# A change to a kernel

A Trainium2 kernel in raw Bass. Each change is traced through the code before it is run; then its result is given, and at the end why.

## The inputs

From the reference program:

~~~python
kernel_name = 'mk_sandwich_d1_jaxref_r4_7f2b18'
~~~

The reference program's inputs, by name, type and shape:

~~~text
L0_attn_x: float32 [16, 1024, 256]
L0_attn_w_qkv: float32 [256, 768]
L0_attn_w_proj: float32 [256, 256]
L0_ffn_W_base: float32 [256, 256]
L0_ffn_b_base: float32 [256]
L0_ffn_Wd1: float32 [8, 256, 64]
L0_ffn_bd1: float32 [8, 64]
L0_ffn_Wd2: float32 [8, 64, 256]
L0_ffn_bd2: float32 [8, 256]
L0_ffn_Wa_down: float32 [8, 256, 64]
L0_ffn_ba_down: float32 [8, 64]
L0_ffn_Wa_up: float32 [8, 64, 256]
L0_ffn_ba_up: float32 [8, 256]
~~~

## The kernel

This version passes the check below. Parts that the changes do not touch are left out, as marked.

~~~python
from contextlib import ExitStack
import concourse.bass as bass
from concourse import mybir
F32 = mybir.dt.float32
F16 = mybir.dt.float16
U32 = mybir.dt.uint32
ALU = mybir.AluOpType
ACT = mybir.ActivationFunctionType
AX = mybir.AxisListType
class Signal:
    def __init__(self, sem, per_batch, unit=1):
        self.sem, self.per_batch, self.unit = sem, per_batch, unit
    def at(self, batch, events):
        return (batch * self.per_batch + events) * self.unit
def first(batch):
    return isinstance(batch, int) and batch == 0
def sandwich_kernel(nc, x, w_qkv, w_proj, W_base, b_base, Wd1, bd1, Wd2, bd2, Wa_down, ba_down, Wa_up, ba_up, out):
    B, N, C = x.shape
    P = 128
    T = N // P
    KC = C // P
    HEADS, M = 16, 64
# ... lines 23 to 25 left out
    NE, _, HID = Wd1.shape
    EP = NE // 2
    EH = NE * HID
    HALF = N // 2
# ... lines 30 to 41 left out
    with ctx:
        def sb(name, shape, dt=F32):
            return ctx.enter_context(nc.sbuf_tensor(name, shape, dt))
# ... lines 45 to 47 left out
        ident = sb("ident", [P, P], F16)
# ... lines 49 to 64 left out
        wqkv = sb("wqkv", [P, 2, KC, 3 * C], F16)
# ... lines 66 to 116 left out
        X = sb("X", [P, PAIRS, XA])
        T1 = sb("T1", [P, PAIRS, XA])
        K2Tc = T1[:, :, :].rearrange("p a n -> p (a n)")[:, 0:PAIRS * M].rearrange("p (a m) -> p a m", a=PAIRS)
        G7 = sb("G7", [P, PAIRS, M])
        Bc = sb("Bc", [P, PAIRS, M])
        Wt = sb("Wt", [P, 2, P])
        u325 = sb("u325", [P, PAIRS, D])
        Z = sb("Z", [P, 3, PAIRS, D])
        Yblk = sb("Yblk", [P, PAIRS, HD2])
        dmaxb = Wt[0:PAIRS, 0, :].rearrange("p (j m) -> p j m", j=2)
        x16 = sb("x16", [P, T, 2, C], F16)
        x2T = sb("x2T", [P, T, 2, KC, P], F16)
        H = sb("H", [P, 2, T, EH], F16)
        xsum = sb("xsum", [P, KC])
        acc = sb("acc", [P, EP])
        accx = sb("accx", [P, EP, 2])
        x2c = sb("x2c", [P, 2, T])
        x2col = sb("x2col", [P, 2])
        negl = sb("negl", [1, NE])
        top8 = sb("top8", [1, 8])
        idx8 = sb("idx8", [1, 8], U32)
        dsel = sb("dsel", [P, 2, KC, HID], F16)
        usel = sb("usel", [HID + 1, C])
        bsel = sb("bsel", [HID, 1])
        hid = sb("hid", [HID + 1, N])
        ringA = [ctx.enter_context(nc.psum_tensor(f"ringA{i}", [P, 512], F32)) for i in range(3)]
        ringF = [ctx.enter_context(nc.psum_tensor(f"ringF{i}", [P, 512], F32)) for i in range(2)]
        NS = [ctx.enter_context(nc.psum_tensor(f"NS{i}", [P, 512], F32)) for i in range(2)]
# ... lines 145 to 153 stand in the diff
        USES_A += [("s1", k) for k in range(8)] + [("ss", 1)] + [("s1", k) for k in range(8, 16)]
        USES_A += [("pr", 0), ("pr", 1), ("pl", 0), ("pr", 2), ("pr", 3)]
        AHEAD = ("pl",)
        USES_F = ([("xs", 0)] + [("h", k) for k in range(T)] + [("gr", k) for k in range(EP)] + [("ls", 0)]
                  + [("dn", k) for k in range(2)] + [("ff", k) for k in range(4)])
        USES_F += [("pad", 0)] * (len(USES_F) % 2)
        USES_A += [("pad", 0)] * (-len(USES_A) % 3)
        kinds = {}
        for kind, k in USES_A + USES_F + [("sv", 3), ("ss", 3)]:
            kinds[kind] = max(kinds.get(kind, 0), k + 1)
        full = {kind: sig("full_" + kind, n) for kind, n in kinds.items()}
        freed = {kind: sig("freed_" + kind, n) for kind, n in kinds.items()}
        def bank(kind, k):
            if (kind, k) in USES_A:
                return ringA[USES_A.index((kind, k)) % 3]
            if kind == "sv":
                return (NS[0], NS[1], NS[0], KV)[k]
            if kind == "ss" and k != 1:
                return (KV, None, KV, NS[1])[k]
            return ringF[USES_F.index((kind, k)) % 2]
        def last_reader(b, kind, k):
            uses, n = (USES_A, 3) if (kind, k) in USES_A else (USES_F, 2)
            at = uses.index((kind, k))
            if kind in AHEAD:
                b = b - 1
            if at < n:
                b, at = b - 1, max(u for u in range(len(uses)) if u % n == at) + n
            last = isinstance(b, int) and b == B - 1
# ... lines 182 to 204 left out
        xt_in = sig("x_transposed", 2, 16)
# ... lines 206 to 240 left out
        x2hi = sig("x2hi", 2)
# ... lines 242 to 297 left out
        def _(sp):
# ... lines 299 to 313 left out
            def first_transposes():
                for g in range(2):
                    sp.wait_ge(xlo.sem, xlo.at(0, g + 1))
                    sp.dma_start_transpose(xT[:, 4 * g:4 * g + 4, :, :, :].rearrange("p t a k n -> p (t a k) n"),
                                           xin16[:, 4 * g:4 * g + 4, :].rearrange("p t c -> p (t c)")).then_inc(xt_in.sem, 16)
# ... lines 319 to 324 left out
            def residual(b):
                if not first(b):
# ... lines 327 to 335 left out
            def transposes(b):
                if not first(b):
                    sp.wait_ge(full["pk"].sem, full["pk"].at(b - 1, 8))
                    sp.sem_inc(s_apart, 1)
                    sp.wait_ge(full["pv"].sem, full["pv"].at(b - 1, 4))
                    sp.sem_inc(s_apart, 1)
                for g in range(2):
                    sp.wait_ge(xlo.sem, xlo.at(b, g + 1))
                    sp.sem_inc(s_apart, 1)
                    sp.dma_start_transpose(xT[:, 4 * g:4 * g + 4, :, :, :].rearrange("p t a k n -> p (t a k) n"),
                                           xin16[:, 4 * g:4 * g + 4, :].rearrange("p t c -> p (t c)")).then_inc(xt_in.sem, 16)
# ... lines 347 to 355 left out
            def fold_rows3(b):
                sp.wait_ge(freed["f3"].sem, freed["f3"].at(b, 1))
# ... lines 358 to 360 left out
            def body(b, more):
                if more:
                    sp.wait_ge(full["pl"].sem, full["pl"].at(b, 1))
                    sp.sem_inc(s_apart, 1)
                    sp.wait_ge(xt_in.sem, xt_in.at(b, 2))
                    sp.sem_inc(s_apart, 1)
                    sp.dma_start(xin[:, :, :], tok(x[b + 1, :, :])).then_inc(x_in.sem, 16)
                for j in range(4):
                    if j == 2:
                        if not first(b):
# ... lines 371 to 374 left out
                    sp.wait_ge(freed["pk"].sem, freed["pk"].at(b, 2 * j + 2))
                    sp.sem_inc(s_apart, 1)
                    S = KS if j < 2 else QS
                    for q in range(4):
                        if j == 2 and q == 2 and not first(b):
# ... lines 380 to 388 left out
                if not first(b):
# ... lines 390 to 393 left out
            for b in range(2, B - 1):
                body(b, True)
            body(B - 1, False)
            transposes2(B - 1)
            store(B - 1)
            sp.wait_ge(y_out.sem, y_out.at(B - 1, 1))
        @block.gpsimd
        def _(pool):
# ... lines 402 to 479 left out
            def norm1(b):
                inverse_std(b, 0, eps_ln)
                for g in range(2):
# ... lines 483 to 487 left out
                    else:
                        if not first(b):
# ... lines 490 to 503 left out
            def values16(b):
                for k in range(4):
                    rows = slice(2 * k, 2 * k + 2)
                    pool.wait_ge(freed["pv"].sem, freed["pv"].at(b, k + 1))
                    pool.sem_inc(s_apart, 1)
                    if k == 0 and not first(b):
# ... lines 510 to 524 left out
            def norm2(b):
                inverse_std(b, 2, eps_ln)
                if not first(b):
# ... lines 528 to 531 left out
                for g in range(2):
                    pool.wait_ge(x2hi.sem, x2hi.at(b, g + 1))
# ... lines 534 to 545 left out
            def body(b, more):
                if not first(b):
# ... lines 548 to 552 left out
                if first(b):
# ... lines 554 to 561 left out
            for b in range(2, B - 1):
                body(b, True)
            body(B - 1, False)
            norm2(B - 1)
            ffn_residual(B - 1)
        @block.scalar
        def _(act):
# ... lines 569 to 581 left out
            def staged(b, js):
                for j in js:
                    if j >= 2:
                        act.wait_ge(stk[j - 2].sem, stk[j - 2].at(b, 12))
                    for h in range(2):
                        k = 2 * j + h
                        A(stage[:, j % 2, 0, h * HALF:(h + 1) * HALF], take(b, "pk", k)[:, :], ACT.Copy)\
                            .then_inc(pk_hi.sem, 1)
# ... lines 590 to 606 left out
            def values(b, ks):
                for k in ks:
                    A(V[:, 2 * k:2 * k + 2, :, :], take(b, "pv", k)[:, :].rearrange("p (t a d) -> p t a d", t=2, a=PAIRS),
                      ACT.Copy).then_inc(freed["pv"].sem, 1)
# ... lines 611 to 613 left out
            def kernel2_transposed(b):
                act.wait_ge(k2t_full.sem, k2t_full.at(b, 2))
                for q in range(2):
                    A(K2Tc[:, 4 * q:4 * q + 4, :], NS[0][:, 4 * M * q:4 * M * (q + 1)].rearrange("p (a m) -> p a m", a=4), ACT.Copy)\
                        .then_inc(k2t_blk.sem, 1)
            def fold_rows3(b):
                A(F3T[:, :], take(b, "f3", 0)[0:2 * PAIRS, :].bitcast(F16)[:, 0:P], ACT.Copy).then_inc(freed["f3"].sem, 1)
            def fold_rows1(b):
                A(F1T, take(b, "f1", 0)[0:4 * PAIRS, :].bitcast(F16), ACT.Copy).then_inc(freed["f1"].sem, 1)
            def exp3(b, k):
# ... lines 624 to 630 left out
                elif k == 0 and not first(b):
# ... lines 632 to 641 left out
            def ns_copy(b, k):
                for q in range(2):
                    act.wait_ge(ns_b.sem, ns_b.at(b, 2 * k + q + 1))
                    A(T1[:, 4 * q:4 * q + 4, :], NS[q][:, 0:4 * XA].rearrange("p (a n) -> p a n", a=4), ACT.Copy)\
# ... lines 646 to 650 left out
            def halves2(b, groups):
                if not first(b):
                    act.wait_ge(full["gr"].sem, full["gr"].at(b - 1, EP))
                for g in groups:
                    act.wait_ge(xn2.sem, xn2.at(b, 4 * g + 4))
                    A(x16[:, 4 * g:4 * g + 4, 0, :], yout[:, 4 * g:4 * g + 4, :], ACT.Copy).then_inc(x2hi.sem, 1)
# ... lines 657 to 664 left out
                    A(hid[0:HID, k * HALF:(k + 1) * HALF], take(b, "dn", k)[0:HID, :], ACT.Relu,
                      scale=scale_w[0:HID, 3:4], bias=bsel[:, 0:1]).then_inc(freed["dn"].sem, 1)
            def ffn_out(b, k):
                A(yout[:, 2 * k:2 * k + 2, :], take(b, "ff", k)[:, :].rearrange("p (t c) -> p t c", t=2), ACT.Copy)\
                    .then_inc(freed["ff"].sem, 1)
            def ffn_reduction():
                act.wait_ge(s_set.sem, DVE_FFN_SCALES)
                act.wait_ge(s_setp.sem, POOL_CONSTS)
                for e in range(2):
                    rows = slice(e * HID, (e + 1) * HID)
                    for q in range(EP):
                        ins = A(rcol[rows, q:q + 1], ringF[1][rows, q * NE + 2 * q + e:q * NE + 2 * q + e + 1], ACT.Copy)
                ins.then_inc(s_red.sem, 1)
                for e in range(2):
                    rows = slice(e * HID, (e + 1) * HID)
                    blocks = ringF[0][rows, :].rearrange("p (q n) -> p q n", q=EP)[:, :, e * HID:(e + 1) * HID]
                    A(R2[rows, :, e * HID:(e + 1) * HID], blocks, ACT.Identity, scale=hid_sc[rows, 0:1])
                    A(R2[rows, :, P + C + e * HID:P + C + (e + 1) * HID], blocks, ACT.Identity, scale=hid_sc[rows, 3:4])
                act.wait_ge(s_red.sem, 1)
                A(rcol[:, :], rcol[:, :], ACT.Identity, scale=hid_sc[:, 2:3]).then_inc(s_red.sem, 1)
                act.wait_ge(s_red.sem, 2)
                for q in range(EP):
                    ins = A(R2[:, q, P:P + C], f_w2[:, q, :], ACT.Identity, scale=hid_sc[:, 1:2], bias=rcol[:, q:q + 1])
                ins.then_inc(s_red.sem, 1)
            def body(b, more):
                ffn = not first(b)
                staged(b, (0, 1))
                landmarks(b)
# ... lines 693 to 704 stand in the diff
                fold_rows3(b)
                kernel2_exp(b)
                if ffn:
                    for t in (1, 2, 3):
                        hidden(b - 1, t)
                for k in range(16):
                    exp3(b, k)
                    if k == 6:
                        kernel2_transposed(b)
                    if ffn and k in (1, 3, 5, 7):
                        hidden(b - 1, 4 + k // 2)
                fold_rows1(b)
                for k in range(5):
                    ns_copy(b, k)
                    if ffn and k == 4:
                        adapter(b - 1)
                    if first(b) and k == 0:
                        act.wait_ge(s_setpe.sem, 1)
                        for c in range(KC):
                            A(f_w2T[:, c, :, :], ringF[c][:, :].rearrange("p (q n) -> p q n", q=EP), ACT.Copy).then_inc(s_w2t.sem, 1)
                    if 1 <= k < 4:
                        exp1(b, 2 * k - 2)
                        exp1(b, 2 * k - 1)
                    if k == 3:
                        exp1(b, 6)
                        exp1(b, 7)
                    if more and 1 <= k < 3:
                        halves1(b + 1, (k - 1,))
# ... lines 733 to 735 left out
                if first(b):
# ... lines 737 to 747 left out
            for b in range(2, B - 1):
                body(b, True)
            body(B - 1, False)
            halves2(B - 1, (0, 1))
            sums2(B - 1)
            for t in range(T):
                hidden(B - 1, t)
            adapter(B - 1)
            for k in range(4):
                ffn_out(B - 1, k)
        @block.tensor
        def _(pe):
            MM = nc.tensor.matmul
            TR = nc.tensor.transpose
            made = [0]
            def ffn_weights(part):
# ... lines 764 to 770 left out
                elif part == 1:
                    pe.wait_ge(s_w2t.sem, 2)
                    for k in range(KC):
                        MM(ringF[0][:, :], onesm, f_d1[:, k, :], start=k == 0, stop=False)
                    MM(ringF[0][:, :], neg1, f_b1, start=False, stop=True)
# ... lines 776 to 778 left out
                    for k in range(KC):
                        MM(ringF[1][:, C:2 * C], onesm, f_base[:, k, :], start=k == 0, stop=k == KC - 1)
                    for e in range(NE):
                        for k in range(KC):
                            ins = MM(ringF[1][0:HID, 32 + e:33 + e], f_dn[:, k, e * HID:(e + 1) * HID], onesf[:, 0:1],
                                     start=k == 0, stop=k == KC - 1)
                    ins.then_inc(s_setpe.sem, 1)
                elif part == 2:
                    pe.wait_ge(s_set.sem, DVE_FFN_SUMS)
                    for q in range(EP):
                        for k in range(KC):
                            MM(ringF[0][:, q * P:(q + 1) * P], f_w2T[:, k, q, :], f_w2T[:, k, q, :], start=k == 0, stop=k == KC - 1)
                    for q in range(EP):
                        for k in range(KC):
                            MM(ringF[1][:, q * NE:(q + 1) * NE], f_w2T[:, k, q, :], b2T[:, k, :], start=k == 0, stop=k == KC - 1)
                    pe.wait_ge(s_set.sem, DVE_FFN_MAX)
                    TR(ringF[1][0:4, P:2 * P], amax[:, 0:4], identf[:, :])
                    for k in range(KC):
                        ins = MM(ringF[1][0:1, 64:64 + NE], onesf[:, 0:1], b2s[:, k, :], start=k == 0, stop=k == KC - 1)
                    ins.then_inc(s_setpe.sem, 1)
                elif part == 3:
                    pe.wait_ge(s_set.sem, DVE_FFN_ROWS)
                    MM(ringF[1][:, 80:84], mxb, identf[0:4, 0:4], start=True, stop=True).then_inc(s_setpe.sem, 1)
            pe.wait_ge(s_set.sem, DVE_QKV_MAX)
            TR(ringF[0][0:4, 0:P], amax[:, 0:4], identf[:, :]).then_inc(s_qkvpe.sem, 1)
            pe.wait_ge(s_set.sem, DVE_QKV_ROWS)
            MM(ringF[1][:, 80:84], mxb, identf[0:4, 0:4], start=True, stop=True).then_inc(s_qkvpe.sem, 1)
            PASSES = ((0, 0), (1, 0), (0, 1))
            def three(dst, left, right):
                n = 0
                for k in range(KC):
                    for a, c in PASSES:
                        ins = MM(dst, left(a, k), right(c, k), start=n == 0, stop=n == 3 * KC - 1)
                        n += 1
                return ins
            def done(ins, kind):
                ins.then_inc(full[kind].sem, 1)
            def get(b, kind, k):
                reader, batch, events = last_reader(b, kind, k)
# ... lines 818 to 823 stand in the diff
                ps = get(b, "pl", 0)
                for k in range(KC):
                    for t in range(T):
                        for h in range(2):
                            ins = MM(ps[:, k * M + 8 * t:k * M + 8 * t + 8],
                                     xin16[:, t, h * C + k * P:h * C + (k + 1) * P], pool16[:, :],
                                     start=h == 0, stop=h == 1)
                done(ins, "pl")
            def landmark_stacks(b):
                pe.wait_ge(freed["kl"].sem, freed["kl"].at(b, 1))
                for k in range(2):
                    ps = get(b, "lk", k)
                    for i in range(2):
                        q = 2 * k + i
                        for a, part in enumerate((0, 0, 1)):
                            ins = MM(ps[32 * a:32 * a + 32, i * 2 * P:(i + 1) * 2 * P], ident[:, 32 * q:32 * q + 32],
                                     LB[:, 0, part, :, :].rearrange("p g n -> p (g n)"), start=True, stop=True)
                    done(ins, "lk")
                ps = get(b, "lk", 2)
                for q in range(4):
                    for a, part in enumerate((0, 1, 0)):
                        ins = MM(ps[32 * a:32 * a + 32, q * P:(q + 1) * P], ident[:, 32 * q:32 * q + 32],
                                 LC[:, part, :, :].rearrange("p g m -> p (g m)"), start=True, stop=True)
                done(ins, "lk")
                pe.wait_ge(freed["ql"].sem, freed["ql"].at(b, 1))
                for k in range(2):
                    ps = get(b, "lq", k)
                    for i in range(2):
                        q = 2 * k + i
                        for a, part in enumerate((0, 0, 1)):
                            ins = MM(ps[32 * a:32 * a + 32, i * 2 * P:(i + 1) * 2 * P], ident[:, 32 * q:32 * q + 32],
                                     LB[:, 1, part, :, :].rearrange("p g n -> p (g n)"), start=True, stop=True)
                    done(ins, "lq")
            def tokens(b, ks):
                for k in ks:
                    j, h = k // 2, k % 2
                    c0 = (C if j < 2 else 0) + (j % 2) * P
                    ps = get(b, "pk", k)
                    if k == 0 and first(b):
                        pe.wait_ge(freed["pl"].sem, freed["pl"].at(0, 1))
                    done(three(ps[:, :], lambda a, kc: wqkv[:, a, kc, c0:c0 + P],
                               lambda a, kc: xT[:, 4 * h:4 * h + 4, a, kc, :]), "pk")
            def values(b, ks):
                for k in ks:
                    ps = get(b, "pv", k)
                    for i in range(2):
                        t = 2 * k + i
                        ins = three(ps[:, i * C:(i + 1) * C], lambda a, kc: xT[:, t, a, kc, :],
# ... lines 872 to 877 stand in the diff
                for kind, c0 in (("kl", C), ("ql", 0)):
                    ps = get(b, kind, 0)
                    for g in range(2):
                        ins = three(ps[:, g * M:(g + 1) * M], lambda a, kc: wqkv[:, a, kc, c0 + g * P:c0 + (g + 1) * P],
                                    lambda a, kc: xlT[:, a, kc, :])
                    done(ins, kind)
                values(b, (0, 1))
                landmark_stacks(b)
            def kernel2_scores(b):
                pe.wait_ge(freed["lk"].sem, freed["lk"].at(b, 3))
                pe.wait_ge(freed["lq"].sem, freed["lq"].at(b, 2))
                if not first(b):
                    pe.wait_ge(th_done.sem, th_done.at(b - 1, 3))
                for p in range(PAIRS):
                    ins = MM(NS[0][:, p * M:(p + 1) * M], QlB[0:96, p, :], KlC[0:96, p, :], start=True, stop=True)
                ins.then_inc(s2_full.sem, 1)
            def halves(dst, left, right, p):
                for e in range(2):
                    r = slice(e * M, (e + 1) * M)
                    ins = MM(dst[r, :], left[r, p, :], right(r, e, p), start=True, stop=True)
                return ins
            def kernel2_transpose(b):
                pe.wait_ge(k2.sem, k2.at(b, 5))
                if not first(b):
                    pe.wait_ge(th_done.sem, th_done.at(b - 1, 4))
                for q in range(2):
                    for i in range(4):
                        ins = halves(NS[0][:, (4 * q + i) * M:(4 * q + i + 1) * M], K2c,
# ... lines 906 to 910 left out
            def first_iterate(b):
                pe.wait_ge(dm.sem, dm.at(b, 3))
                MM(KV[:, DM + P:DM + P + PAIRS], Wt[0:PAIRS, 0, :], identf[0:PAIRS, 0:PAIRS],
                   start=True, stop=True).then_inc(cb_full.sem, 1)
                pe.wait_ge(k2t_blk.sem, k2t_blk.at(b, 2))
                for p in range(PAIRS):
                    ins = halves(NS[0][:, p * M:(p + 1) * M], K2Tc, lambda r, e, p: K2Tc[r, p, :], p)
                ins.then_inc(a0_full.sem, 1)
            def maxima3(b, k):
                p, h = k // 2, k % 2
                if k == 0:
                    pe.wait_ge(stk[0].sem, stk[0].at(b, 12))
                if p == 4:
                    pe.wait_ge(stk[1].sem, stk[1].at(b, 12))
                ps = get(b, "m3", k)
                done(MM(ps[:, :], QlB[0:96, p, :], KS[0:96, p, h * HALF:(h + 1) * HALF], start=True, stop=True), "m3")
            def maxima1(b, k):
# ... lines 928 to 931 left out
                for i in range(4):
                    p = 4 * h + i
                    ins = MM(ps[:, i * P:(i + 1) * P], QS[0:96, p, t * P:(t + 1) * P], KlB[0:96, p, :], start=True, stop=True)
                done(ins, "m1")
            def fold3_transpose(b):
                pe.wait_ge(m3_step.sem, m3_step.at(b, 4))
                done(TR(get(b, "f3", 0)[0:2 * PAIRS, :].bitcast(F16)[:, 0:P], F3[:, :, :].rearrange("p a j -> p (a j)"),
                        ident[:, :]), "f3")
            def fold1_transpose(b):
                pe.wait_ge(m1_step.sem, m1_step.at(b, 3))
                ps = get(b, "f1", 0)[0:4 * PAIRS, :].bitcast(F16)
                for t in range(T):
                    ins = TR(ps[:, t * P:(t + 1) * P], F1[:, t, :, :].rearrange("p a j -> p (a j)"), ident[:, :])
                done(ins, "f1")
            def scores3(b, k):
# ... lines 947 to 951 left out
                for j in range(GP):
                    p = g * GP + j
                    ins = MM(ps[:, j * P:(j + 1) * P], KS[0:rows, p, t * P:(t + 1) * P], QlB[0:rows, p, :], start=True, stop=True)
                done(ins, "s3")
            def sum_values(b, k):
                g, t = k // T, k % T
                pe.wait_ge(e_lo.sem, e_lo.at(b, k + 1))
                if k == 0:
                    pe.wait_ge(v16.sem, v16.at(b, 6))
                    if not first(b):
                        pe.wait_ge(w_done.sem, w_done.at(b - 1, 4))
                acc_bank = (KV, NS[1])[g]
                for j in range(GP):
                    p = g * GP + j
                    cols = slice(j * P, (j + 1) * P)
                    MM(acc_bank[:, j * VW:(j + 1) * VW], E16[:, k % 4, 0, cols], V16[:, t, p, 0:VW], start=t == 0 and j == 0,
                       stop=False, skip_group_check=True)
                    ins = MM(acc_bank[:, j * VW + HD2:(j + 1) * VW], E16[:, k % 4, 1, cols], V16[:, t, p, HD2:VW], start=False,
                             stop=t == T - 1, skip_group_check=True)
                ins.then_inc(kv_full.sem, 1)
            def scores1(b, k):
# ... lines 973 to 976 left out
                done(MM(ps[:, :], KlB[:, p, :], QS[:, p, h * HALF:(h + 1) * HALF], start=True, stop=True), "s1")
            def ns_first(b, k):
# ... lines 979 to 982 left out
                for q in range(2):
                    if k:
                        pe.wait_ge(ns_x.sem, ns_x.at(b, 2 * k - 1 + q))
                    for p in range(4 * q, 4 * q + 4):
                        ins = halves(NS[q][:, (p % 4) * XA:(p % 4 + 1) * XA], X[:, :, 0:M], lambda r, e, p: X[r, p, :], p)
                    ins.then_inc(ns_full.sem, 1)
            def ns_second(b, k):
                for q in range(2):
                    pe.wait_ge(ns_t.sem, ns_t.at(b, 2 * k + q + 1))
                    for p in range(4 * q, 4 * q + 4):
                        ins = halves(NS[q][:, (p % 4) * XA:(p % 4 + 1) * XA], Bc, lambda r, e, p: T1[r, p, :], p)
                    ins.then_inc(ns_full.sem, 1)
            def thin(b, i, with_ffn):
# ... lines 996 to 1000 left out
                for p in range(PAIRS):
                    ins = halves(NS[i % 2][:, p * D:(p + 1) * D], left,
# ... lines 1003 to 1006 left out
            def tiled(dst, left, i):
                for j in range(GP):
                    ins = MM(dst[32 * j:32 * j + 32, :], left(j), E[:, (GP * i + j) % ESLOTS, :], start=True, stop=True)
                return ins
            def sum_exponentials(b, i):
                pe.wait_ge(freed["s1"].sem, freed["s1"].at(b, GP * (i + 1)))
                if i == 2:
                    pe.wait_ge(freed["ss"].sem, freed["ss"].at(b, 1))
                if i == 3:
                    pe.wait_ge(freed["sv"].sem, freed["sv"].at(b, 2))
                done(tiled(bank("ss", i), lambda j: sel32[:, :], i), "ss")
            def attend(b, i):
# ... lines 1019 to 1022 left out
                if i == 3:
                    pe.wait_ge(freed["ss"].sem, freed["ss"].at(b, 3))
                done(tiled(bank("sv", i), lambda j: Yblk[:, (i % 2) * GP + j, :], i), "sv")
            def output_projection(b, ks):
                for k in ks:
# ... lines 1028 to 1030 left out
                    for i in range(2):
                        t = 2 * k + i
                        for kc in range(KC):
                            ins = MM(ps[:, i * C:(i + 1) * C], svT[:, kc, t * P:(t + 1) * P], wproj[:, kc, :],
                                     start=kc == 0, stop=kc == KC - 1)
                    done(ins, "pr")
            def channel_sums(b):
                pe.wait_ge(x2hi.sem, x2hi.at(b, 2))
                pe.wait_ge(x2lo.sem, x2lo.at(b, 2))
                ps = get(b, "xs", 0)
                for k in range(KC):
                    n = 0
                    for t in range(T):
                        for part in range(2):
                            ins = MM(ps[:, k:k + 1], x16[:, t, part, k * P:(k + 1) * P], ones16[:, 0:1],
# ... lines 1046 to 1048 left out
            def hidden(b, t):
                if first(b) and t == 0:
# ... lines 1051 to 1055 left out
                for kc in range(KC):
                    for a, c in PASSES:
                        ins = MM(ps[:, :], x2T[:, t, a, kc, :], wd1[:, c, kc, :], start=n == 0, stop=n == 5)
                        n += 1
                done(ins, "h")
            def gram(b, q, tiles):
# ... lines 1062 to 1065 left out
                for t in tiles:
                    first, last = t == 0, t == T - 1
                    for i, (a, dst, src) in enumerate((
# ... lines 1069 to 1071 left out
                        ins = MM(dst, H[:, a, t, own], src, start=first and i == 0, stop=last and i >= 3, skip_group_check=True)
                if T - 1 in tiles:
                    done(ins, "gr")
            def losses(b):
# ... lines 1076 to 1078 left out
                MM(ps[0:1, 0:NE], onesf[:, 0:1], accx[:, :, :].rearrange("p q e -> p (q e)"), start=True, stop=False)
                for k in range(KC):
                    ins = MM(ps[0:1, 0:NE], xsum[:, k:k + 1], m2b2T[:, k, :], start=False, stop=k == KC - 1)
                done(ins, "ls")
            def adapter(b):
                pe.wait_ge(sel.sem, sel.at(b, 3))
                for k in range(2):
                    ps = get(b, "dn", k)
                    done(three(ps[0:HID, :], lambda a, kc: dsel[:, a, kc, :],
                               lambda a, kc: x2T[:, 4 * k:4 * k + 4, a, kc, :]), "dn")
            def ffn_bank(b, k):
                if k:
                    get(b, "ff", k)
                else:
                    pe.wait_ge(freed["dn"].sem, freed["dn"].at(b, 2))
            def ffn_part(b, k, i, part):
                t = 2 * k + i
                reg = bank("ff", k)[:, i * C:(i + 1) * C]
                for n in range(2 * part, 2 * part + 2):
                    kc, (a, c) = n // 3, PASSES[n % 3]
                    if n < 3 * KC:
                        MM(reg, x2T[:, t, a, kc, :], wbase[:, c, kc, :], start=n == 0, stop=False)
                    elif n == 3 * KC:
                        ins = MM(reg, hid[:, t * P:(t + 1) * P], usel[:, :], start=False, stop=True)
                        if i == 1:
                            done(ins, "ff")
            def ffn(b, k):
                ffn_bank(b, k)
                for i in range(2):
                    for part in range(4):
                        ffn_part(b, k, i, part)
            def body(b, more):
                ffn_too = not first(b)
# ... lines 1112 to 1138 stand in the diff
                        hidden(b - 1, 4 + k // 2)
                    if k == 10:
                        denominator_rows(b)
                    if k == 12:
                        first_iterate(b)
                sum_values(b, 13)
                if ffn_too:
                    gram(b - 1, 0, range(0, T // 2))
                for k in range(14, 16):
                    sum_values(b, k)
                fold1_transpose(b)
                if ffn_too:
                    gram(b - 1, 0, range(T // 2, T))
                for k in range(5):
                    ns_first(b, k)
                    if first(b):
                        ffn_weights(k)
                    if ffn_too and k < 3:
                        gram(b - 1, k + 1, range(0, T // 2))
                    elif ffn_too and k == 3:
                        losses(b - 1)
                    elif ffn_too:
                        adapter(b - 1)
                    if 1 <= k < 4:
                        scores1(b, 2 * k - 2)
                        scores1(b, 2 * k - 1)
                    ns_second(b, k)
                    if k == 3:
# ... lines 1167 to 1171 left out
                    if ffn_too and k == 4:
                        ffn(b - 1, 0)
                for i in range(4):
                    thin(b, i, ffn_too and i > 0)
                    if i == 0:
                        sum_exponentials(b, 1)
                attend(b, 0)
                for k in range(8, 11):
                    scores1(b, k)
                attend(b, 1)
                for k in range(11, 14):
                    scores1(b, k)
                sum_exponentials(b, 2)
                for k in range(14, 16):
                    scores1(b, k)
                attend(b, 2)
                sum_exponentials(b, 3)
                output_projection(b, (0, 1))
                attend(b, 3)
                if more:
                    pool_tokens(b + 1)
                output_projection(b, (2, 3))
            pe.wait_ge(s_set.sem, 1)
            pool_tokens(0)
            pe.wait_ge(s_set.sem, DVE_QKV)
            pe.wait_ge(s_const.sem, 32)
            body(0, True)
            body(1, True)
# ... lines 1200 to 1206 stand in the diff
                gram(B - 1, q, range(T))
            losses(B - 1)
            adapter(B - 1)
            for k in range(4):
                ffn(B - 1, k)
        @block.vector
        def _(dve):
            V_ = nc.vector
            made = [0]
            def step(ins):
                made[0] += 1
                ins.then_inc(s_set.sem, 1)
                dve.wait_ge(s_set.sem, made[0])
            def both(ins_list):
                step(ins_list[-1])
            def token_statistics(b, i, src, ready, per, tiles):
                for t in tiles:
                    if t % per == 0:
                        dve.wait_ge(ready.sem, ready.at(b, t // per + 1))
                    V_.bn_stats(stats[:, i, t, :], src[:, t, :]).then_inc(st_done[i].sem, 1)
            def aggregate(b, i):
                dve.wait_ge(st_done[i].sem, st_done[i].at(b, T))
                dve.sem_inc(s_apart, 1)
                for t in range(T):
                    V_.bn_aggr(mv[:, i, t, :], stats[:, i, t, :]).then_inc(st_done[i].sem, 1)
            amx = lambda dst, src, ax: V_.tensor_reduce(dst, src, ax, ALU.max, apply_absolute_value=True)
            def split(src, col, hi, lo):
                step(V_.tensor_scalar(src, src, inv_w[:, col:col + 1], None, ALU.mult))
# ... lines 1235 to 1239 left out
            def scales(cols):
                step(V_.tensor_scalar(scale_w[:, cols], ringF[1][:, 80 + cols.start:80 + cols.stop], TINY, None, ALU.max))
                step(V_.tensor_scalar(scale_w[:, cols].bitcast(U32), scale_w[:, cols].bitcast(U32), 0x7F800000, None, ALU.bitwise_and))
                step(V_.reciprocal(inv_w[:, cols], scale_w[:, cols]))
            dve.wait_ge(s_setp.sem, POOL_EARLY)
            V_.reduce_sum(head_mask[:, :], hm4.rearrange("p q j -> p j q"), AX.X)
            step(V_.tensor_copy(ident[:, :], identf[:, :]))
# ... lines 1247 to 1259 left out
            split(f_qkv, 0, wqkv[:, 0, :, :], wqkv[:, 1, :, :])
# ... lines 1261 to 1311 left out
            def staged(b, ks):
                for k in ks:
                    j, h = k // 2, k % 2
                    dve.wait_ge(pk_hi.sem, pk_hi.at(b, k + 1))
                    cols = slice(h * HALF, (h + 1) * HALF)
                    V_.tensor_tensor(stage[:, j % 2, 1, cols], bank("pk", k)[:, :], stage[:, j % 2, 0, cols],
                                     ALU.subtract).then_inc(freed["pk"].sem, 1)
            def landmarks(b):
                for n, kind in enumerate(("kl", "ql")):
# ... lines 1321 to 1324 left out
                    for h in range(2):
                        cols = slice(h * M, (h + 1) * M)
                        ins = V_.scalar_tensor_tensor(out=LB[:, n, 1, :, cols], in0=ps, scalar=head_mask[:, h:h + 1],
                                                      in1=LB[:, n, 0, :, cols], op0=ALU.mult, op1=ALU.subtract)
                    ins.then_inc(freed[kind].sem, 1)
            bcast = lambda v, n: v.unsqueeze(2).to_broadcast([v.shape[0], PAIRS, n])
            def kernel2_softmax(b):
                dve.wait_ge(s2_full.sem, s2_full.at(b, 1))
                s2 = NS[0][:, :].rearrange("p (a m) -> p a m", a=PAIRS)
# ... lines 1334 to 1352 left out
            def first_iterate(b):
# ... lines 1354 to 1357 left out
                V_.tensor_tensor(X[:, :, 0:M], NS[0][:, :].rearrange("p (a m) -> p a m", a=PAIRS), bcast(cinv[:, :], M),
                                 ALU.mult).then_inc(a0_done.sem, 1)
            def maxima3(b, k):
                V_.reduce_max(mx3[:, k // 2, k % 2:k % 2 + 1], take(b, "m3", k)[:, :], AX.X).then_inc(freed["m3"].sem, 1)
            def fold3_rows(b):
                dve.wait_ge(freed["m3"].sem, freed["m3"].at(b, 16))
# ... lines 1364 to 1384 left out
            def values_take(b, g):
                dve.wait_ge(kv_full.sem, kv_full.at(b, T * (g + 1)))
                V_.tensor_copy(kvs[:, 4 * g:4 * g + 4, :], (KV, NS[1])[g][:, 0:GP * VW].rearrange("p (a n) -> p a n", a=GP))                    .then_inc(w_done.sem, 1)
# ... lines 1388 to 1408 left out
            def ns_b_blocks(b, k):
                dve.wait_ge(ns_g.sem, ns_g.at(b, k + 1))
                for q in range(2):
                    dve.wait_ge(ns_full.sem, ns_full.at(b, 4 * k + q + 1))
                    ps = NS[q][:, 0:4 * XA].rearrange("p (a n) -> p a n", a=4)
                    V_.scalar_tensor_tensor(out=Bc[:, 4 * q:4 * q + 4, :], in0=ps[:, :, 0:M], scalar=-0.25,
                                            in1=G7[:, 4 * q:4 * q + 4, :], op0=ALU.mult, op1=ALU.add).then_inc(ns_b.sem, 1)
            def ns_update(b, k):
                for q in range(2):
                    dve.wait_ge(ns_full.sem, ns_full.at(b, 4 * k + q + 3))
                    ps = NS[q][:, 0:4 * XA].rearrange("p (a n) -> p a n", a=4)
                    V_.scalar_tensor_tensor(out=X[:, 4 * q:4 * q + 4, :], in0=X[:, 4 * q:4 * q + 4, :], scalar=3.25,
                                            in1=ps, op0=ALU.mult, op1=ALU.add).then_inc(ns_x.sem, 1)
            def thin(b, i):
                dve.wait_ge(th_full.sem, th_full.at(b, i + 1))
                ps = NS[i % 2][:, 0:PAIRS * D].rearrange("p (a d) -> p a d", a=PAIRS)
# ... lines 1425 to 1435 left out
            def invert_sums(b, i, part):
                cols = slice((i // 2) * HALF + part * HALF // 2, (i // 2) * HALF + (part + 1) * HALF // 2)
                if part == 0:
                    dve.wait_ge(full["ss"].sem, full["ss"].at(b, i + 1))
                ins = V_.reciprocal(svT[:, i % 2, cols], bank("ss", i)[:, part * HALF // 2:(part + 1) * HALF // 2])
                if part:
                    ins.then_inc(freed["ss"].sem, 1)
            def attended(b, i):
                half = svT[:, i % 2, (i // 2) * HALF:(i // 2 + 1) * HALF]
                dve.wait_ge(freed["ss"].sem, freed["ss"].at(b, i + 1))
# ... lines 1446 to 1459 left out
            def gram(b, q):
                if q == 0:
                    if not first(b):
# ... lines 1463 to 1465 left out
                if first(b) and q == 0:
# ... lines 1467 to 1470 left out
                dve.wait_ge(freed["gr"].sem, freed["gr"].at(b, EP))
                dve.wait_ge(x2s.sem, x2s.at(b, 4))
                for e in range(2):
                    ins = V_.tensor_scalar(accx[:, :, e], acc[:, :], half_mask[:, e:e + 1], x2col[:, 1:2], ALU.mult, ALU.add)
                ins.then_inc(ax.sem, 1)
            def route(b):
                V_.scalar_tensor_tensor(out=negl[:, :], in0=take(b, "ls", 0)[0:1, 0:NE], scalar=-1.0, in1=b2sq[:, :],
                                        op0=ALU.mult, op1=ALU.subtract).then_inc(freed["ls"].sem, 1)
                dve.wait_ge(freed["ls"].sem, freed["ls"].at(b, 1))
                dve.sem_inc(s_apart, 1)
                V_.max(top8[:, :], negl[:, :]).then_inc(rt.sem, 1)
                dve.wait_ge(rt.sem, rt.at(b, 1))
                dve.sem_inc(s_apart, 1)
                V_.max_index(idx8[:, :], top8[:, :], negl[:, :]).then_inc(rt.sem, 1)
                dve.wait_ge(rt.sem, rt.at(b, 2))
                dve.sem_inc(s_apart, 1)
                if first(b):
                    dve.wait_ge(s_setp.sem, POOL_DONE)
                expert = V_.value_load(idx8[0:1, 0:1], min_val=0, max_val=NE - 1)
                V_.tensor_copy(dsel[:, :, :, :].rearrange("p a k h -> p (a k h)"),
                               wdown[:, bass.ds(expert, 1), :, :, :].rearrange("p e a k h -> p (e a k h)")).then_inc(sel.sem, 1)
                V_.tensor_copy(usel[:, :], wup[:, bass.ds(expert, 1), :].rearrange("p e c -> p (e c)")).then_inc(sel.sem, 1)
                V_.tensor_copy(bsel[:, :], bdownT[:, bass.ds(expert, 1)]).then_inc(sel.sem, 1)
            def body(b, more):
                ffn = not first(b)
                staged(b, range(4))
                landmarks(b)
                if ffn:
# ... lines 1499 to 1510 stand in the diff
                    for t in range(3):
                        hidden(b - 1, t)
                for k in range(16):
                    maxima1(b, k)
                    if ffn and k == 0:
                        hidden(b - 1, 3)
                    if ffn and k in (2, 4, 6, 8):
                        hidden(b - 1, 3 + k // 2)
                    if k == 2:
                        kernel2_normalise(b)
                    if more and k in (1, 3, 5, 7):
                        token_statistics(b + 1, 0, xin, x_in, T, range(k - 1, k + 1))
                    if more and k == 8:
                        aggregate(b + 1, 0)
                    if k == 8:
                        denominator_sums(b)
                    if ffn and k == 9:
                        sum_of_squares(b - 1)
                    if k == 11:
                        denominator_maxima(b)
                    if k == 13:
                        first_iterate(b)
                    if k == 14:
                        ns_linear(b, 0)
                fold1_rows(b)
                values_take(b, 1)
                values_place(b)
                for k in range(5):
# ... lines 1539 to 1542 left out
                    if k < 4:
# ... lines 1544 to 1550 left out
                        if first(b) and k == 1:
                            ffn_sums()
                        if first(b) and k == 2:
                            ffn_rows()
                        if first(b) and k == 3:
# ... lines 1556 to 1582 left out
            for b in range(2, B - 1):
                body(b, True)
            body(B - 1, False)
            attn_residual(B - 1)
            statistics(B - 1, 2, xres, x1_done, 4)
            for t in range(T):
                hidden(B - 1, t)
            sum_of_squares(B - 1)
            for q in range(EP):
                gram(B - 1, q)
            losses(B - 1)
            route(B - 1)
            statistics(B - 1, 3, yout, freed["ff"], 2)
# ... lines 1596 to 1616 left out
~~~

## The check

Each version is built for the chip and then run in the instruction-level simulator with its race detector on. The run must end, and the outputs must be finite and agree with the reference within bounds. A version can fail by a data race, a semaphore race, a deadlock, NaN or inf, wrong values, a read of memory that it has not written, or a refusal by the build. The simulator fills memory that was never written with NaN and refuses most reads of bytes that still belong to an earlier tile.

## Change 1, to the kernel above

~~~diff
--- before.py
+++ after.py
@@ -145,9 +145,8 @@
         KV = ctx.enter_context(nc.psum_tensor("KV", [P, 512], F32))
         USES_A = ([("pk", k) for k in range(4)] + [("kl", 0), ("ql", 0)] + [("pv", k) for k in range(2)]
                   + [("lk", k) for k in range(3)] + [("lq", k) for k in range(2)] + [("pk", k) for k in (4, 5)]
-                  + [("m3", k) for k in range(4)] + [("pk", 6), ("m3", 4), ("pk", 7)]
-                  + [("m3", k) for k in range(5, 9)] + [("pv", 2)] + [("m3", k) for k in range(9, 13)] + [("pv", 3)]
-                  + [("m3", k) for k in range(13, 16)] + [("f3", 0)])
+                  + [("m3", k) for k in range(4)] + [("pv", 2)] + [("m3", k) for k in range(4, 8)] + [("pv", 3), ("pk", 6)]
+                  + [("m3", 8), ("m3", 9), ("pk", 7)] + [("m3", k) for k in range(10, 16)] + [("f3", 0)])
         for k in range(16):
             USES_A += [("m1", k), ("s3", k)]
         USES_A += [("f1", 0)]
@@ -693,12 +692,12 @@
                 values(b, (0, 1))
                 landmark_stack(b)
                 staged(b, (2,))
+                values(b, (2, 3))
                 if ffn:
                     halves2(b - 1, (0,))
                 staged(b, (3,))
                 if ffn:
                     halves2(b - 1, (1,))
-                values(b, (2, 3))
                 if ffn:
                     sums2(b - 1)
                     hidden(b - 1, 0)
@@ -818,6 +817,12 @@
                 if not (isinstance(batch, int) and batch < 0):
                     pe.wait_ge(reader.sem, reader.at(batch, events))
                 return bank(kind, k)
+            def keep_warm(cols, times=1):
+                for _ in range(times):
+                    MM(NS[1][:, 0:cols], ident[:, :], wqkv[:, 0, 0, 0:cols], start=True, stop=True)
+            def stir(times):
+                for _ in range(times):
+                    MM(NS[1][:, 264:392], ident[:, :], wqkv[:, 0, 0, 0:P], start=False, stop=False, skip_group_check=True)
             def pool_tokens(b):
                 pe.wait_ge(xhi.sem, xhi.at(b, 2))
                 pe.wait_ge(xlo.sem, xlo.at(b, 2))
@@ -872,6 +877,8 @@
                                     lambda a, kc: wqkv[:, a, kc, 2 * C:3 * C])
                     done(ins, "pv")
             def project(b):
+                if first(b):
+                    keep_warm(512, 10)
                 pe.wait_ge(xt_in.sem, xt_in.at(b, 2))
                 tokens(b, range(4))
                 pe.wait_ge(freed["pl"].sem, freed["pl"].at(b, 1))
@@ -1112,27 +1119,37 @@
                 project(b)
                 tokens(b, (4, 5))
                 kernel2_scores(b)
-                for k in range(4):
+                if not first(b):
+                    pe.wait_ge(freed["ss"].sem, freed["ss"].at(b - 1, 4))
+                for k in range(16):
+                    if k not in (0, 4, 8, 10):
+                        keep_warm(512)
                     maxima3(b, k)
-                tokens(b, (6,))
-                for k in range(4, 16):
-                    maxima3(b, k)
-                    if k == 4:
-                        tokens(b, (7,))
-                    if k in (8, 12):
-                        values(b, (k // 4,))
+                    if k in (3, 7):
+                        values(b, (k // 4 + 2,))
+                    if k in (7, 9):
+                        keep_warm(512, 2)
+                        tokens(b, (k // 2 + 3,))
                 if ffn_too:
                     channel_sums(b - 1)
                     hidden(b - 1, 0)
+                if first(b):
+                    keep_warm(512, 6)
                 fold3_transpose(b)
+                if first(b):
+                    keep_warm(512, 6)
                 if ffn_too:
                     for t in (1, 2, 3):
                         hidden(b - 1, t)
                 for k in range(16):
                     maxima1(b, k)
                     scores3(b, k)
+                    if k in (1, 2, 4):
+                        keep_warm(512)
                     if k >= 3:
                         sum_values(b, k - 3)
+                    if 11 <= k < 15:
+                        stir(2)
                     if k == 6:
                         kernel2_transpose(b)
                     if ffn_too and k in (1, 3, 5, 7):
@@ -1200,7 +1217,11 @@
             for b in range(2, B - 1):
                 body(b, True)
             body(B - 1, False)
+            pe.wait_ge(freed["ss"].sem, freed["ss"].at(B - 1, 4))
+            pe.wait_ge(x2hi.sem, x2hi.at(B - 1, 1))
+            keep_warm(512, 12)
             channel_sums(B - 1)
+            keep_warm(512, 12)
             for t in range(T):
                 hidden(B - 1, t)
             for q in range(EP):
@@ -1499,12 +1520,10 @@
                     attn_residual(b - 1)
                     statistics(b - 1, 2, xres, x1_done, 4)
                 staged(b, (4, 5))
-                for k in range(4):
+                for k in range(16):
+                    if k in (8, 10):
+                        staged(b, (k // 2 + 2,))
                     maxima3(b, k)
-                for k in range(4, 16):
-                    maxima3(b, k)
-                    if k == 4:
-                        staged(b, (6, 7))
                 fold3_rows(b)
                 kernel2_softmax(b)
                 if ffn:
~~~

### Trace

1. The hunks in order.
 - USES_A: `pk` 6, 7 and `pv` 2, 3 move among the `m3` uses of ringA.
 - ACT body: `values(b, (2, 3))` moves ahead of `halves2(b - 1, (0,))`.
 - PE helpers: `keep_warm` writes NS[1][:, 0:cols]; `stir` writes NS[1][:, 264:392] with start=False.
 - `project`: ten warm matmuls when b is 0.
 - PE body: a new wait on `freed["ss"]`, a reordered m3 loop, warm matmuls, and `stir`.
 - PE tail: waits on `freed["ss"]` and `x2hi`, then 24 warm matmuls.
 - DVE body: `staged(6)` at k=8 and `staged(7)` at k=10.

2. Does USES_A match PE issue order? The new list runs pk4, pk5, m3 0-3, pv2, m3 4-7, pv3, pk6, m3 8, m3 9, pk7, m3 10-15, f3. On PE, k=3 gives `values(3 // 4 + 2)` = pv2. At k=7 come pv3 and then `tokens(7 // 2 + 3)` = pk6. At k=9 comes 9//2+3 = pk7, and 9 is not in (3, 7). The orders agree. The m3 count is 4+4+2+6 = 16 and the old one was 4+1+4+4+3 = 16, so the length and every later slot stay the same.

3. Do the consumers follow the same order? DVE reads pk4, pk5, m3 0-7, then at k=8 `8 // 2 + 2` = 6, m3 8, m3 9, at k=10 index 7, and m3 10-15. That matches. ACT takes pk4, pk5, pv2, pv3, pk6, pk7, which also matches.

4. Can the ring of three lock up? m3 8 reuses the slot of m3 7, m3 9 that of pv3, pk7 that of pk6, and m3 10 that of m3 8. pk6 is freed by DVE `staged(6)`, which needs `pk_hi` 7 from ACT `staged(3)`. ACT produces it from pk6 alone, before taking pk7. DVE then reads m3 8, which PE issued without needing pk7. pk7 needs only pk6 freed, so no cycle forms.

5. Does ACT `staged(3)` now hang on anything new? It waits on `stk[1]` at 12. SP issues those stores at j=1 after `freed["pk"]` 4, which comes from landmark-phase work. pk7 now lies behind m3 8, which waits on `stk[1]` itself. SP reaches j=1 before the extra residual or transpose work gated by `j == 2`, so `stk[1]` depends on neither `halves2(b-1, (1,))` nor pk7. The loop stays open.

6. ACT and Pool: `halves2(b - 1, (0,))` waits on `xn2` from Pool. Values 2 and 3 now come earlier, so any Pool wait on `freed["pv"]` 3 or 4 is met sooner. They need PE to pass m3 3 (for pv2) and m3 7 (for pv3), which need DVE's `maxima3`. That follows `attn_residual` and the statistics of b-1, not ACT's halves2. Part of the Pool body is left out, but the move removes a dependency of `pv` on Pool and adds none.

7. Could the earlier write of V rows 4-7 overtake Pool's reads in batch b-1? The old position sat behind `xn2`, so this order needs another source. PE `sum_values` at k=0 waits `v16.at(b, 6)` before using all eight tiles of V16. The later `full["pv"]` of the next batch is issued after it, and ACT's `take` waits on that. Rows 0-3 were already written ahead of `halves2`. The lines that increment `v16` are left out; PE's use of every tile after this single wait implies that six is the whole batch.

8. xT: can SP overwrite it before the moved reads? `transposes(b)` waits `full["pk"].at(b - 1, 8)` and `full["pv"].at(b - 1, 4)`. Both totals cover pk7 and pv3, whichever comes last.

9. NS[1] at the start of batch b: which readers from b-1 remain? Bank use shows sv1 and ss3 there. ss3 is read by DVE `invert_sums(b-1, 3)`, whose second part raises `freed["ss"]` to the fourth event. The new `pe.wait_ge(freed["ss"].sem, freed["ss"].at(b - 1, 4))` precedes the first warm matmul, at k=1. `kinds["ss"]` is 4 because ("ss", 3) is in the list, so `at` counts four per batch. sv1 was retired earlier by `if i == 3: ... freed["sv"].at(b, 2)`. sv3 lies in KV.

10. Can that wait hang? DVE `attended(b-1, 3)` itself waits on that same fourth event and supplies svT to `output_projection(b-1, (2, 3))`, which PE issued earlier. The exact projection wait is not printed. `invert_sums` needs only ss3, which is already issued, and nothing from batch b's m3.

11. Batch 0: the ten warm matmuls come after `pe.wait_ge(s_set.sem, DVE_QKV)`. `ident` is written by an early DVE step and `wqkv[:, 0, 0, 0:512]` by `split(f_qkv, 0, ...)`. With C=256 the row holds 768 columns, so 512 fit. The printed setup work uses ringF, not NS[1]. Operands are fp16, the output is 512 fp32 columns in one bank, and K=128: legal, as one matmul output must fit a 2 KiB bank.

12. Later in batch b, warm matmuls at k=1, 2, 4 precede `sum_values(b, 8)`, which runs at k=11. Before it only KV is accumulated (g=0). Fold-phase warm matmuls in batch 0 come earlier still. PE writes land in issue order, and the warm matmuls and `sum_values` all have K=128 operands from partition 0 (one row tile), so these same-bank writes need no semaphore.

13. Does `stir` corrupt sums? At k=11, `sum_values(b, 8)` runs first with start at t=0, j=0, which clears the whole bank's bits. Two stirs follow, and again at k=12, 13, 14. They carry start=False, so they clear no bits, and their columns are 264-391. The sums occupy 0 to GP*VW. VW is left out, but GP=4 with VW of at most 66 ends at or below 264, and C over eight pairs gives HD2=32; hi, lo and a denominator column or two fit 66. The first stir overwrites cleared columns and the rest add finite values that nobody reads.

14. Is there a bank conflict during `stir`? DVE `values_take(b, 1)` waits `kv_full` at 16, from `sum_values(15)`. The last stir is at k=14, and PE matmuls complete in order, so the read comes after it. `ns_first` later writes with start=True, so leftover stir bits do not matter.

15. NS[0] and KV: `kernel2_scores`, the K2 transpose and the first iterate use these, and neither new helper touches them.

16. Tail: `freed["ss"].at(B-1, 4)` guards NS[1]. `x2hi.at(B-1, 1)` comes from ACT `halves2(B-1, (0, 1))`, which waits on gram of B-2, issued within body(B-1), and on Pool. No PE tail work stands ahead of it. `channel_sums` still waits for both `x2hi` and `x2lo`.

17. Weighing: the riskiest new access is the first `keep_warm` into NS[1] at k=1, against DVE's read of ss3. The `freed["ss"]` wait at four closes it. The remaining doubts are the unseen VW and the unseen `v16` counts. No printed line leads to a fault, so the forecast is that the version passes.

Verdict before the run: it passes the check (chance of passing: 87 in 100).

### Result

The version passed the check. It also gave the right result on a Trainium2 chip.

## Why change 1 passed

A near version failed with a semaphore race:

~~~text
SemaphoreRace: PE (I-8373) waits for semaphore $171 x_transposed >= 16, which can be met by SP (I-72) (incremented it to 16) and also by SP (I-74) (incremented it to 32): on hardware the wait may pass after either.
~~~

From that version to this one:

~~~diff
--- before.py
+++ after.py
@@ -879,6 +879,5 @@
             def project(b):
                 if first(b):
-                    pe.wait_ge(xt_in.sem, xt_in.at(0, 1))
-                    keep_warm(512, 8)
+                    keep_warm(512, 10)
                 pe.wait_ge(xt_in.sem, xt_in.at(b, 2))
                 tokens(b, range(4))
~~~

The place where this version could most easily have broken is the start of `project`, where warm matmuls were added before the transposed input is used. `first_transposes` issues two SP transposes (`for g in range(2)`). Each ends in `.then_inc(xt_in.sem, 16)`, and no wait on the first one's completion stands between them.

The near version put `pe.wait_ge(xt_in.sem, xt_in.at(0, 1))`, a threshold of 16, before its eight warm matmuls. The message names that wait: it can be met by SP I-72 and also by I-74.

The Trainium skill's DMA page gives the rule. DMAs issued by one engine need not complete in order, and with two in flight on one semaphore, early engine completions of the second can fill the count of the first.

This version keeps only `pe.wait_ge(xt_in.sem, xt_in.at(b, 2))`, which in batch 0 is 32, the whole sum of both transposes. The ten warm matmuls need no earlier wait. They read `ident` and `wqkv`, which the printed setup writes before PE passes `DVE_QKV`, and they never read `xT`.

In later batches the other new hazard, `NS[1]` against DVE's read of `ss` 3, is closed by `pe.wait_ge(freed["ss"].sem, freed["ss"].at(b - 1, 4))`.

The trace in hindsight. The forecast was right. Steps 9 and 11 carried it: they close the bank and the operands of the warm matmuls. No step tested the remaining `xt_in` wait at 32 against the two unordered SP transposes, the point where the near version failed.

Step 5 is false in "which comes from landmark-phase work": the fourth `freed["pk"]` event comes from DVE's `staged(b, range(4))`, which runs before `landmarks(b)`. Its conclusion stands.

Step 13 guessed VW as at most 66, and step 7 inferred the `v16` count from PE's single wait, since the lines that increment it are left out. Steps 6 and 10 also met left-out waits. The pass and the correct chip result show no fault from any of these on those runs, though they do not print VW.

To carry over. When a change adds a wait for the first of several DMAs that share one semaphore, check whether each increment that the wait does not count is ordered after the wait, or after the increments that it counts; if one is ordered after neither, let the threshold count that increment too, give each DMA its own semaphore, or make the issuing engine wait for the first DMA before it issues the next.
